# A change to a kernel

A Trainium2 kernel in raw Bass. Each change is traced through the code before it is run; then its result is given, and at the end why.

## The inputs

From the reference program:

~~~python
kernel_name = 'mk_decoder_preln_d1_seqx_r8_9f9217'
~~~

The reference program's inputs, by name, type and shape:

~~~text
x: float32 [128, 64, 128]
ctx_1024: float32 [128, 64, 128]
mask_Bx1xSxS2_bf0: bool [128, 1, 64, 64]
L0_attn_qkv_w: float32 [384, 128]
L0_attn_qkv_b: float32 [384]
L0_attn_out_w: float32 [128, 128]
L0_attn_out_b: float32 [128]
L0_xattn_wq_w: float32 [128, 128]
L0_xattn_wq_b: float32 [128]
L0_xattn_wk_w: float32 [128, 128]
L0_xattn_wk_b: float32 [128]
L0_xattn_wv_w: float32 [128, 128]
L0_xattn_wv_b: float32 [128]
L0_xattn_wo_w: float32 [128, 128]
L0_xattn_wo_b: float32 [128]
L0_xattn_ln_g: float32 [128]
L0_xattn_ln_b: float32 [128]
L0_ffn_centroids: float32 [8, 128]
L0_ffn_ln_g: float32 [8, 128]
L0_ffn_ln_b: float32 [8, 128]
L0_ffn_w1: float32 [8, 512, 128]
L0_ffn_b1: float32 [8, 512]
L0_ffn_w2: float32 [8, 128, 512]
L0_ffn_b2: float32 [8, 128]
~~~

## The kernel

This version passes the check below. Parts that the changes do not touch are left out, as marked.

~~~python
from contextlib import ExitStack
import numpy as np
import concourse.bass as bass
from concourse import mybir
FP32 = mybir.dt.float32
F32R = mybir.dt.float32r
BF16 = mybir.dt.bfloat16
I32 = mybir.dt.int32
U32 = mybir.dt.uint32
ALU = mybir.AluOpType
ACT = mybir.ActivationFunctionType
AX = mybir.AxisListType
P = 128
D = 128
H, HD = 16, 8
SQ = 64
J = 2
TG = J * P
E, F = 8, 512
FC = F // P
# ... lines 21 to 24 left out
C_M, C_V, C_RS, C_A, C_R, C_C, C_AL, C_ID = range(D, D + 8)
# ... lines 26 to 28 left out
    def at(self, n, name):
        if isinstance(n, int):
            n = min(n, self.total - 1)
        return n * len(self.names) + (self.names.index(name) + 1)
    def done(self, name):
        assert self.names[self.next] == name, (self.names[self.next], name)
        self.next = (self.next + 1) % len(self.names)
        return self.sem, 1
# ... lines 37 to 42 left out
    def done(self, name):
        return self.piece[name].done(name)
# ... lines 45 to 49 left out
        self.par = c % 2
# ... lines 51 to 54 left out
class Block:
# ... lines 56 to 63 left out
    def on(self, k):
        return Block(self.c + k, self.it, self.step)
# ... lines 66 to 70 left out
        if alone or eng.engine in (mybir.EngineType.Pool, mybir.EngineType.SP):
# ... lines 72 to 74 left out
def wait(eng, steps, n, name, alone=False):
    if isinstance(steps, Stage):
        steps = steps.piece[name]
    wait_for(eng, steps.sem, steps.at(n, name), alone)
def wait_dma(eng, sems, g, count=1):
    wait_for(eng, sems[g.par], (g.half + 1) * (16 * count))
def decoder_kernel(nc, x, ctx, mask, wself, wcross, bcol, brow, cent, w1t, lngb, b1c, w2t, b2r,
# ... lines 82 to 84 left out
    NT = T // P
# ... lines 86 to 92 stand in the diff
    c_rows = ctx.rearrange("b s d -> (b s) d")
# ... lines 94 to 97 left out
    with es:
# ... lines 99 to 106 left out
        wcx = sb("wcx", [P, 4 * D + E])
        wc = wcx[:, 0:4 * D].rearrange("p (i d) -> p i d", i=4)
        WOX = wcx[:, 3 * D:4 * D + E]
        bc = sb("bc", [P, 6])
        br = sb("br", [P, 6, D])
        BO, BO2, LNG, LNB = (br[:, i, :] for i in range(4))
        gc = sb("gc", [P, 2 * E])
# ... lines 114 to 116 left out
        orow = sb("orow", [P, 2 * D + 3 * E])
        kr = orow[:, 2 * D:2 * D + 3 * E]
        woT = sb("woT", [P, P])
# ... lines 120 to 125 left out
        identf = cf[:, o:o + P]
# ... lines 127 to 149 left out
        ones_b = sb("ones_b", [P, P], BF16)
        bkv = sb("bkv", [P, 2 * D], BF16)
        bo = sb("bo", [P, 2 * D + 3 * E], BF16)
# ... lines 153 to 157 left out
        mean_m = sb("mean_m", [P, P])
        bvx = sb("bvx", [P, P])
        w1 = sb("w1", [P, E, F])
        w2 = sb("w2", [P, E, FC, D])
        gb = sb("gb", [P, 2, E])
        b1 = sb("b1", [P, E, FC])
        b2 = sb("b2", [P, E, D])
# ... lines 165 to 168 left out
        xT = two("xT", [P, TG])
# ... lines 170 to 176 left out
        mt = two("mt", [P, J, 2, 4, 4], BF16)
# ... lines 178 to 180 left out
        on = two("on", [P, J, 2, 8, HD])
# ... lines 182 to 185 left out
        x1 = two("x1", [P, J, D])
        xn1 = two("xn1", [P, J, D + 3 * E])
        xT1 = two("xT1", [P, TG])
        q2 = two("q2", [P, TG])
        kv2 = two("kv2", [P, J, 2, D])
        mt2 = two("mt2", [P, 2, J, SQ])
        av = two("av", [P, TG])
        y1 = two("y1", [P, J, D + 3 * E])
# ... lines 194 to 215 left out
        cnt = sb("cnt", [P, E])
# ... lines 217 to 240 left out
        pri = sb("pri", [P, E], I32)
# ... lines 242 to 244 left out
        xh = two("xh", [P, D])
        bs = [sb(f"bs{i}", [P, D]) for i in range(RB)]
        xhT = two("xhT", [P, P])
        w1b = two("w1b", [P, F])
        hT = two("hT", [P, FC, P])
        yb = two("yb", [P, D])
        yo = [sb(f"yo{i}", [P, D]) for i in range(4)]
        quad = es.enter_context(nc.psum_tensor("quad", [P, 4, 512], FP32))
# ... lines 253 to 262 stand in the diff
        pe_s = stage_steps("pe_scores_for_max", "s0 s1 s2 s3 | m")
        pe_a = stage_steps("pe_attention", "s0 s1 s2 s3 | p0 | p1")
        pe_t = stage_steps("pe_cross", "cT | out | KV | xT | gram | Q2 | A | o2")
# ... lines 266 to 268 left out
        ac_a = stage_steps("act_exp", "e0 | e1")
        ac_t = stage_steps("act_cross", "cT | kv | n | xT | Q2 | A | s0 s1")
# ... lines 271 to 275 left out
        dv_t = stage_steps("dve_cross", "x1 | b0 b1 a0 a1 | mt | y1")
        dv_r = stage_steps("dve_route", "w0 w1 | b0 b1 a0 a1 | ab | af | g | i0 i1 | f | o | al | rk | tot | pr | sl | si")
# ... lines 278 to 299 left out
        s_part = sem("setup_output_bias")
        s_kv = sem("setup_key_value_bias")
# ... lines 302 to 305 left out
        s_pads = sem("pad_rows_known")
# ... lines 307 to 314 left out
        ffn = {k: Steps(sem(f"ffn_{k}"), k, NBLK) for k in
# ... lines 316 to 318 left out
        def wait_b(eng, kind, n):
            wait(eng, ffn[kind], n, kind)
# ... lines 321 to 323 left out
            wait_for(eng, d_o[b.c % 4], b.quarter * 16)
# ... lines 325 to 331 stand in the diff
        def rounds(one, count, early=None):
# ... lines 333 to 336 left out
        BANK = {
# ... lines 338 to 356 left out
            "values_keys0": bank[5],
            "values_keys1": bank[6],
# ... lines 359 to 374 stand in the diff
        @block.sync
        def _(sp):
            i1 = 4 * SQ + D + P
            def late_loads(i):
                if i == 0:
                    for dst, src in ((cf[:, i1:cf.shape[1]], consts[:, i1:cf.shape[1]]), (nqf[:, :], negq),
                                     (nkf[:, :], negk)):
                        sp.dma_start(dst, src).then_inc(d_const, 16)
# ... lines 383 to 454 left out
        def _(pe):
# ... lines 456 to 461 left out
            BEFORE = {
# ... lines 463 to 488 left out
                "values": [(dv_t, "y1", -4), (dv_s, "x", -2), (ac_t, "Q2", -4), (ac_t, "xT", -4),
# ... lines 490 to 505 stand in the diff
            }
            setup = {"bank": None}
            def free(g, use):
                if (use, g.n - NG) in DRAIN:
                    stage, name, n = DRAIN[use, g.n - NG]
                    wait(pe, stage, NG + n, name)
                    return
                if setup["bank"] is not None and BANK[use] is setup["bank"]:
                    pe.wait_ge(s_part, 1)
# ... lines 515 to 517 left out
            def constants():
                pe.wait_ge(d_bias, 16 * N_BIAS)
                pe.wait_ge(s_masks, 1)
                to = SETUP
# ... lines 522 to 598 left out
            def weighted(g, h_):
# ... lines 600 to 603 left out
                to = BANK["weighted"].rearrange("p (j a r q) -> p j a r q", j=J, a=2, r=4)
# ... lines 605 to 611 left out
            def ctx_turned(g):
# ... lines 613 to 618 left out
                for j in range(J):
                    last = tr(BANK["ctx_turned"][:, j * P:(j + 1) * P], cin[g.par][:, j, :], identf)
# ... lines 621 to 630 stand in the diff
                    mm(at("projected", g)[:, 0:J * D], ones_b[:, :], bo[:, 0:D].unsqueeze(1).broadcast_to((P, J, D)),
                       start=True, stop=False)
                wait(pe, dv_a, g.n, "tr")
# ... lines 634 to 638 left out
            def x1_turned(g):
                wait(pe, ac_t, g.n, "n")
# ... lines 641 to 656 stand in the diff
                    mm(BANK["cross_keys_values"], ones_b[:, :], bkv[:, :].unsqueeze(1).broadcast_to((P, J, 2 * D)),
# ... lines 658 to 663 left out
            def cross_queries(g):
# ... lines 665 to 671 stand in the diff
                free(g, "values_keys0")
# ... lines 673 to 682 left out
            def attended(g):
# ... lines 684 to 693 left out
                last.then_inc(*pe_t.done("A"))
# ... lines 695 to 712 stand in the diff
                wait(pe, dv_r, g.n, "o")
                free(g, "ranks")
# ... lines 715 to 739 left out
            def expert(b):
                if b.c == NB1:
                    pe.wait_ge(s_tab, 2)
                return nc.tensor.value_load(bti[0:1, 0, bass.ds(b.n, 1)], min_val=0, max_val=E - 1)
# ... lines 744 to 751 stand in the diff
                    wait(pe, ac_a, NG - 1, "e1")
                if b.c == 1:
                    wait(pe, ac_t, NG - 3, "A")
                    wait(pe, dv_a, NG - 1, "ot")
                    wait(pe, dv_t, NG - 1, "mt")
                if b.c < 2:
                    wait_b(pe, "act_w1", b.n)
                wait_b(pe, "act_xT", b.n)
                for c in range(FC):
                    last = mm(HT[u][c // 2][:, (c % 2) * P:(c % 2 + 1) * P], w1b[u][:, c * P:(c + 1) * P],
                              xhT[u][:, :], start=True, stop=True)
                last.then_inc(*ffn["pe_h"].done("pe_h"))
# ... lines 764 to 778 stand in the diff
            g28, g29, g30, g31 = (Group(NG - k) for k in (4, 3, 2, 1))
# ... lines 780 to 788 stand in the diff
            transposed(Block(2))
            for c in range(1, NBLK + 1):
# ... lines 791 to 793 left out
                if c < NBLK:
                    e1 = expert(Block(c))
# ... lines 796 to 819 stand in the diff
            act, cp = nc.scalar.activation, nc.scalar.copy
# ... lines 821 to 862 left out
            def max_high(g):
# ... lines 864 to 867 left out
                act(mt[g.par][:, :, 0, :, :], mx[g.par][:, :, :].rearrange("p r (j i) -> p j r i", i=4), ACT.Copy,
                    scale=-1.0).then_inc(*ac_f.done("hi"))
# ... lines 870 to 887 left out
            def norm_x1(g):
                wait(ac, pe_t, g.n - 2, "xT")
                wait(ac, dv_t, g.n - 2, "y1")
                wait(ac, po_t, g.n, "mr")
                for j in range(J):
                    last = act(xn1[g.par][:, j, 0:D], x1[g.par][:, j, :], ACT.Identity, scale=rs["T"][g.par][:, j:j + 1],
                               bias=mr[g.par][:, j:j + 1])
                last.then_inc(*ac_t.done("n"))
            def x1_turned(g):
# ... lines 897 to 908 stand in the diff
                wait(ac, pe_t, g.n, "A")
                cp(av[g.par][:, :], at("attended", g)[:, 0:TG]).then_inc(*ac_t.done("A"))
            def squares(g):
                wait(ac, po_t, g.n - 2, "eps2")
                wait(ac, dv_t, g.n, "y1")
# ... lines 914 to 916 left out
            def token_ids(g):
# ... lines 918 to 920 left out
                cp(pay[g.par][:, :, C_ID].bitcast(I32), tok_i[:, g.n * J:(g.n + 1) * J]).then_inc(*ac_r.done("id"))
            def exp_affinity(g):
                wait(ac, dv_r, g.n - 2, "al")
                wait(ac, po_r, g.n, "z")
                act(ea[g.par][:, :], zn[g.par][:, :], ACT.Exp, scale=-1.0).then_inc(*ac_r.done("ea"))
                wait(ac, ac_r, g.n, "ea")
                act(ea1[g.par][:, :], ea[g.par][:, :], ACT.Copy, bias=1.0).then_inc(*ac_r.done("al1"))
                wait(ac, po_r, g.n, "mr")
# ... lines 929 to 935 stand in the diff
                wait_b(ac, "pe_h", b.n)
                for c in range(2):
                    last = act(hT[u][:, c, :], HT[u][0][:, c * P:(c + 1) * P], ACT.Relu,
                               bias=b1[:, bass.ds(e, 1), c])
                last.then_inc(*ffn["act_relu"].done("act_relu"))
# ... lines 941 to 948 left out
            def base(b):
# ... lines 950 to 952 left out
                act(bs[q][:, :], rb[q][:, 0:D], ACT.Identity, scale=rb[q][:, C_R:C_R + 1],
                    bias=rb[q][:, C_C:C_C + 1]).then_inc(*ffn["act_base"].done("act_base"))
            def first_two(b):
                ac.wait_ge(d_late, 16 * N_LATE)
                ac.wait_ge(d_weights, 16 * N_WEIGHTS)
                ac.wait_ge(s_tab, 1)
# ... lines 959 to 966 stand in the diff
                stage(g, 5, attended)
# ... lines 968 to 989 left out
            g28, g29, g30, g31 = (Group(NG - k) for k in (4, 3, 2, 1))
            def step(b, e0, last):
# ... lines 992 to 994 left out
                if e2 is not None:
                    stage_w1(b.on(2), e2)
                    turned(b.on(2), e2)
                return e2
# ... lines 999 to 1034 stand in the diff
            v = nc.vector
            def stats(stage, g, src, dst, key, b, a):
                for j in range(J):
                    v.bn_stats(stat[key][g.par][:, j, :], src(j)).then_inc(*stage.done(f"{b}{j}"))
# ... lines 1039 to 1041 left out
            def identities():
# ... lines 1043 to 1054 left out
                for h_ in range(2):
                    at = slice(64 * h_, 64 * h_ + 64)
                    last = v.tensor_copy(ii[at, :, :], identf[at, at].unsqueeze(1).broadcast_to((64, 2, SQ)))
                last.then_inc(s_zero, 1)
            def picks():
                v.memset(pick[64:128, :, :, :], 0.0).then_inc(s_zero, 1)
                dv.wait_ge(s_zero, 5)
                for b in range(2):
                    at = slice(64 + 32 * b, 96 + 32 * b)
# ... lines 1064 to 1068 left out
                for c in range(2):
                    at = slice(64 * c, 64 * c + 64)
                    v.tensor_copy(headmask64[at, :], headmask[at, 64 * c:64 * c + 64])
                dv.wait_ge(s_pool, 2)
                for k in range(2):
                    v.memset(ohb[k][:, J, :], 0.0)
                    v.memset(xn1[k][:, :, D:D + 3 * E], 0.0)
# ... lines 1076 to 1092 stand in the diff
                dv.wait_ge(done, at + 6)
# ... lines 1094 to 1101 stand in the diff
                v.tensor_reduce(row_mean[:, 1:2], BO2, AX.X, ALU.add).then_inc(s_mean, 1)
# ... lines 1103 to 1106 left out
                v.tensor_scalar(row_mean[:, :], row_mean[:, :], -1.0 / D, None, ALU.mult).then_inc(s_mean, 1)
                v.memset(kd[:, E:2 * E], 0.0)
                v.tensor_tensor(cT, cT, from_[:, 2 * D:2 * D + E], ALU.subtract).then_inc(s_gain, 1)
# ... lines 1110 to 1112 left out
                v.tensor_scalar(orow[:, D:2 * D], BO2, row_mean[:, 1:2], None, ALU.add).then_inc(s_part, 1)
                v.tensor_scalar(ln_c[:, 0:1], ln_c[:, 0:1], row_mean[:, 1:2], None, ALU.add)
                dv.wait_ge(s_gain, 1)
                v.tensor_scalar(kd[:, 2 * E:3 * E], cT, ln_c[:, 2:3], None, ALU.mult)
# ... lines 1117 to 1126 stand in the diff
                stats(dv_l, g, lambda j: xin[g.par][:, j, :], lambda j: mv["L"][g.par][:, j, :], "L", "b", "a")
# ... lines 1128 to 1185 left out
            def x1_sum(g):
                wait_dma(dv, d_xr, g)
                wait(dv, dv_r, g.n - 2, "w1")
                wait(dv, dv_t, g.n - 2, "a1")
                wait(dv, pe_t, g.n, "out")
                v.tensor_tensor(x1[g.par][:, :, :].rearrange("p j d -> p (j d)"), at("projected", g)[:, 0:TG],
                                xr[g.par][:, :, :].rearrange("p j d -> p (j d)"), ALU.add
                                ).then_inc(*dv_t.done("x1"))
            def stats_x1(g):
                wait(dv, dv_t, g.n, "x1")
                wait(dv, po_t, g.n - 2, "mr")
                stats(dv_t, g, lambda j: x1[g.par][:, j, :], lambda j: mv["T"][g.par][:, j, :], "T", "b", "a")
            def own_head(g):
                wait(dv, pe_t, g.n - 2, "A")
                wait(dv, pe_t, g.n, "gram")
                v.tensor_tensor(mt2[g.par][:, :, :, :],
                                side[:, 1:1 + 2, 0:J * SQ].rearrange("p b (j d) -> p b j d", d=SQ),
                                headmask64[:, :].unsqueeze(1).unsqueeze(1).broadcast_to((P, 2, J, SQ)), ALU.mult
                                ).then_inc(*dv_t.done("mt"))
            def y_sum(g):
# ... lines 1206 to 1208 left out
                wait(dv, dv_r, g.n - 2, "ab")
# ... lines 1210 to 1216 stand in the diff
                wait(dv, po_t, g.n, "x1b")
                wait(dv, po_t, g.n, "zg")
                wait(dv, po_t, g.n, "pow2")
                wait_dma(dv, d_s, g.back(2), J)
                for j in range(J):
                    v.scalar_tensor_tensor(pay[g.par][:, j, 0:D], yg[g.par][:, j, :], sc[g.par][:, j, 0:1],
                                           x1[g.par][:, j, :], ALU.mult, ALU.add).then_inc(*dv_r.done(f"w{j}"))
            def stats_x2(g):
                wait(dv, dv_r, g.n, "w1")
                stats(dv_r, g, lambda j: pay[g.par][:, j, 0:D], lambda j: pay[g.par][:, j, C_M:C_V + 1],
                      "R", "b", "a")
            def scaled_scores(g):
                wait(dv, dv_t, g.n, "y1")
                wait(dv, po_t, g.n, "pow2")
                wait(dv, dv_r, g.n - 2, "af")
                v.tensor_tensor(tm[g.par][:, :, :, :],
                                y1[g.par][:, :, D:D + 3 * E].rearrange("p j (a e) -> p j a e", e=E),
                                sc[g.par][:, :, :].unsqueeze(3).broadcast_to((P, J, 3, E)), ALU.mult
                                ).then_inc(*dv_r.done("ab"))
            def affinities(g):
                wait(dv, dv_r, g.n, "ab")
                wait(dv, dv_r, g.n - 2, "i1")
                v.tensor_reduce(af[g.par][:, :, :], tm[g.par][:, :, :, :].rearrange("p j a e -> p j e a"), AX.X,
                                ALU.add).then_inc(*dv_r.done("af"))
# ... lines 1241 to 1280 left out
            def alpha(g):
                wait(dv, ac_r, g.n, "al1")
                v.reciprocal(pay[g.par][:, :, C_AL], ea1[g.par][:, :]).then_inc(*dv_r.done("al"))
            def place(g):
                wait(dv, dv_r, g.n - 1, "tot")
                wait(dv, dv_r, g.n - 2, "sl")
                wait(dv, pe_r, g.n, "rank")
                v.tensor_tensor(rk[g.par][:, :, :], at("ranks", g)[:, 0:J * E].rearrange("p (j e) -> p j e", e=E),
                                cnt[:, :].unsqueeze(1).broadcast_to((P, J, E)), ALU.add
                                ).then_inc(*dv_r.done("rk"))
            def counted(g):
                wait(dv, dv_r, g.n, "rk")
                v.tensor_tensor(cnt[:, :], cnt[:, :], at("ranks", g)[:, J * E:(J + 1) * E], ALU.add
                                ).then_inc(*dv_r.done("tot"))
                if g.n == GT - 1:
                    wait(dv, dv_r, g.n, "tot")
                    dv.wait_ge(s_early, 1)
                    v.scalar_tensor_tensor(te[:, :], cnt[:, :], -float(P - 1), over[:, :], ALU.add, ALU.add
                                           ).then_inc(s_early, 1)
            def own_rank(g):
                wait(dv, dv_r, g.n, "rk")
                wait(dv, dv_r, g.n, "o")
                v.tensor_tensor(rk[g.par][:, :, :], rk[g.par][:, :, :], ohb[g.par][:, 0:J, :], ALU.mult
                                ).then_inc(*dv_r.done("pr"))
            def slots(g):
                wait(dv, dv_r, g.n, "pr")
                wait(dv, dv_r, g.n - 2, "si")
                v.tensor_reduce(slf[g.par][:, :], rk[g.par][:, :, :], AX.X, ALU.add).then_inc(*dv_r.done("sl"))
            def slot_numbers(g):
                wait(dv, dv_r, g.n, "sl")
                wait_dma(dv, d_s, g.back(2), J)
                v.tensor_scalar(sli[g.par][:, :], slf[g.par][:, :], 0.0, None, ALU.add).then_inc(*dv_r.done("si"))
            def one(g):
# ... lines 1314 to 1321 left out
                stage(g, 8, counted)
                stage(g, 8, slot_numbers)
# ... lines 1324 to 1329 stand in the diff
                stage(g, 5, x1_sum)
                stage(g, 5, stats_x1)
# ... lines 1332 to 1340 left out
            def early_table(k):
                one_ = (P, NB1, E)
                g1, n1 = geb[:, 0:NB1, :], gnb[:, 0:NB1, :]
                if k == 0:
                    v.tensor_tensor(upto[:, :, :], iota8.unsqueeze(2).broadcast_to((P, E, E)),
# ... lines 1346 to 1354 stand in the diff
                    v.tensor_tensor(below[:, :, :], upto[:, :, :], full[:, :].unsqueeze(1).broadcast_to((P, E, E)),
                                    ALU.mult).then_inc(s_early, 1)
                    v.tensor_scalar(step_e[:, :], full[:, :], -float(P), float(CAP), ALU.mult, ALU.add)
                if k == 2:
# ... lines 1359 to 1361 left out
                    v.tensor_tensor(g1, blkno[:, 0:NB1].unsqueeze(2).broadcast_to(one_),
                                    cum1[:, :].unsqueeze(1).broadcast_to(one_), ALU.is_ge).then_inc(s_early, 1)
# ... lines 1364 to 1370 left out
                if k == 4:
# ... lines 1372 to 1376 left out
                    v.tensor_tensor(used[:, 1:E], least[:, 1:E], least[:, 0:E - 1], ALU.subtract).then_inc(s_early, 1)
                if k == 5:
                    dv.wait_ge(s_early, 12)
                    v.tensor_tensor(skip_e[:, :], used[:, 1:E + 1], used[:, 0:E], ALU.subtract).then_inc(s_early, 1)
                    v.tensor_scalar(used_0[:, :], used[:, 0:1], float(P), None, ALU.mult).then_inc(s_early, 1)
                    dv.wait_ge(s_early, 13)
                    v.tensor_scalar(skip_e[:, :], skip_e[:, :], float(P), float(CAP), ALU.mult, ALU.add)
# ... lines 1384 to 1395 stand in the diff
                if i == LOAD_AT + 4:
# ... lines 1397 to 1408 left out
            def last_table(k):
# ... lines 1410 to 1440 left out
                if k == 8:
                    dv.wait_ge(s_chain, 8)
                    v.tensor_tensor(bst[:, NB1:NBLK], bst[:, NB1:NBLK], row_2[:, :], ALU.add).then_inc(s_chain, 1)
                    v.tensor_scalar(bti[:, 0, NB1:NBLK], bex[:, NB1:NBLK], float(E - 1), None, ALU.min)
                if k == 9:
                    dv.wait_ge(s_chain, 9)
                    v.tensor_scalar(bti[:, 1, NB1:NBLK], bst[:, NB1:NBLK], float(E * CAP), None, ALU.min
                                    ).then_inc(s_tab, 1)
# ... lines 1449 to 1478 stand in the diff
            e1, e0 = expert(Block(0)), expert(Block(1))
# ... lines 1480 to 1527 stand in the diff
                    e0 = expert(Block(c + 1))
        @block.gpsimd
        def _(po):
# ... lines 1531 to 1577 left out
            def offset_x1(g):
                first(po, g, d_bias, 16 * N_BIAS)
                wait(po, dv_t, g.n, "a1")
                wait(po, ac_t, g.n, "n")
                v.tensor_tensor(x1[g.par][:, :, :], x1[g.par][:, :, :],
                                LNB.unsqueeze(1).broadcast_to((P, J, D)), ALU.add).then_inc(*po_t.done("x1b"))
# ... lines 1584 to 1593 left out
            def gain(g):
                wait(po, dv_r, g.n - 2, "w1")
                wait(po, dv_t, g.n, "y1")
                v.tensor_tensor(yg[g.par][:, :, :], y1[g.par][:, :, 0:D], LNG.unsqueeze(1).broadcast_to((P, J, D)),
                                ALU.mult).then_inc(*po_t.done("zg"))
# ... lines 1599 to 1608 left out
            def row_scalars(g):
                px = pay[g.par]
                if g.n == 0:
                    po.wait_ge(s_mask, 3)
                wait(po, po_r, g.n, "pow")
                v.tensor_tensor(px[:, :, C_R], pen[:, g.n * J:(g.n + 1) * J], px[:, :, C_RS], ALU.add
                                ).then_inc(*po_r.done("R"))
                v.tensor_tensor(px[:, :, C_C], px[:, :, C_M], px[:, :, C_RS], ALU.mult).then_inc(*po_r.done("mr"))
            def scaled_affinity(g):
                wait(po, ac_r, g.n - 2, "ea")
                wait(po, po_r, g.n, "pow")
                wait(po, dv_r, g.n, "g")
                v.tensor_tensor(zn[g.par][:, :], best[g.par][:, :], pay[g.par][:, :, C_RS], ALU.mult
                                ).then_inc(*po_r.done("z"))
# ... lines 1623 to 1657 left out
                ).then_inc(d_o[b.c % 4], 16)
# ... lines 1659 to 1697 stand in the diff
    t = nb * SQ
# ... lines 1699 to 1704 left out
    scale = 1.0 / np.sqrt(np.float64(HD))
# ... lines 1706 to 1717 left out
    earlier = np.arange(SQ)[None, :] < q[:, None]
# ... lines 1719 to 1758 left out
~~~

## The check

Each version is built for the chip and then run in the instruction-level simulator with its race detector on. The run must end, and the outputs must be finite and agree with the reference within bounds. A version can fail by a data race, a semaphore race, a deadlock, NaN or inf, wrong values, a read of memory that it has not written, or a refusal by the build. The simulator fills memory that was never written with NaN and refuses most reads of bytes that still belong to an earlier tile. The race detector takes semaphore waits and drains, with what follows from them, as order. Queue order serves between TensorE's matmuls and transposes, except in the row-tile case below; on another engine it does not order a compute instruction's write after an earlier compute instruction's read, whatever the distance. It also counts as data races, when nothing orders them, two engines on one PSUM bank and 32-partition quadrant, reads included; two matmuls from different row tiles of one tiling mode into one bank and quadrant; and two Pool instructions in which different Q7 cores both read or both write the same 16 partitions, the cores being counted from each operand's start partition. A wait on an engine's compute instruction covers its earlier compute instructions. Most reads of SBUF or PSUM bytes last written under another tensor's name are refused, padding included.

## Change 1, to the kernel above

~~~diff
--- before.py
+++ after.py
@@ -86,7 +86,7 @@
     NG = NT // J
     CAP = T + P
     NBLK = NT + E - 1
-    NB1, GT = 32, 20
+    NB1, GT = 38, 23
     NB2 = NBLK - NB1
     assert RB <= NB1 and NB1 * P <= GT * TG - E * (P - 1)
     x_rows = x.rearrange("b s d -> (b s) d")
@@ -253,10 +253,10 @@
         side = es.enter_context(nc.psum_tensor("side", [P, 4, 512], FP32))
         bank = [quad[:, i, :] for i in range(4)] + [side[:, i, :] for i in range(4)]
         M = bank[0:2]
-        XT = bank[0:2]
+        YB = bank[4:6]
         HT = [bank[2:4], bank[6:8]]
-        def YB(b):
-            return bank[5] if b.c < SHARED else bank[4 + b.c % 2]
+        def XT(b):
+            return bank[0] if b.c < SHARED else bank[b.c % 2]
         def stage_steps(name, pieces):
             return Stage(name, pieces, NG, sem)
         pe_f = stage_steps("pe_front", "xT | QK | V")
@@ -325,7 +325,7 @@
         block = es.enter_context(nc.Block())
         DEPTH = 8
         FIRST, TOTAL = DEPTH + 2, NG + DEPTH
-        SHARED = 20
+        SHARED = 28
         def stage(g, back, op, *args):
             if g.back(back).within(NG):
                 op(g.back(back), *args)
@@ -359,16 +359,16 @@
             "weighted": bank[7],
             "values": bank[4],
         }
-        MOVED = {"ranks": NG - 4, "projected": NG - 1, "attended": NG - 2}
+        MOVED = {"ranks": NG - 3, "projected": NG - 1, "attended": NG - 2, "x1_turned": NG - 2,
+                 "cross_queries": NG - 2, "cross_output": NG - 2}
         def at(use, g):
-            return bank[4] if use in MOVED and g.n >= MOVED[use] else BANK[use]
+            return bank[1] if use in MOVED and g.n >= MOVED[use] else BANK[use]
         N_CONST, N_BIAS, N_LATE, N_WEIGHTS = 3, 10, 4, 2 * E
         LOAD_AT, WEIGHTS_AT = 4, 10
-        KV_READY, OUT_READY, WHOLE = 8, 9, 3
+        KV_READY, OUT_READY, KV_WHOLE, OUT_WHOLE = 8, 9, 3, 4
         CT = 2
         SETUP = bank[5]
-        EARLY_AT = NG - 4
-        PARTS = 6
+        EARLY_AT = (NG - 4, NG - 1, NG, NG + 1, NG + 2, NG + 3)
         def first(eng, g, sem_, count):
             if g.n == 0:
                 eng.wait_ge(sem_, count)
@@ -490,16 +490,15 @@
                     (ac_f, "V1", -1)],
             }
             DRAIN = {
-                ("x1_turned", -2): (dv_t, "y1", -3),
-                ("ranks", -4): (ac_t, "xT", -2),
-                ("cross_queries", -2): (dv_r, "tot", -4),
-                ("projected", -1): (ac_t, "Q2", -2),
-                ("attended", -2): (dv_t, "x1", -1),
+                ("x1_turned", -2): (ac_a, "e0", -1),
+                ("cross_queries", -2): (ac_t, "xT", -2),
+                ("attended", -2): (ac_t, "Q2", -2),
                 ("cross_output", -2): (ac_t, "A", -2),
-                ("x1_turned", -1): (dv_t, "y1", -2),
+                ("projected", -1): (dv_t, "y1", -2),
+                ("ranks", -3): (dv_t, "x1", -1),
+                ("x1_turned", -1): (dv_r, "tot", -3),
                 ("cross_queries", -1): (ac_t, "xT", -1),
-                ("ranks", -3): (ac_t, "Q2", -1),
-                ("attended", -1): (dv_r, "tot", -3),
+                ("attended", -1): (ac_t, "Q2", -1),
                 ("cross_output", -1): (ac_t, "A", -1),
                 ("ranks", -2): (dv_t, "y1", -1),
                 ("ranks", -1): (dv_r, "tot", -2),
@@ -621,10 +620,10 @@
                 last.then_inc(*pe_t.done("cT"))
             def projected(g):
                 first(pe, g, s_part, 1)
-                if g.n == WHOLE:
+                if g.n == OUT_WHOLE:
                     pe.wait_ge(s_part, OUT_READY)
                 free(g, "projected")
-                if g.n < WHOLE:
+                if g.n < OUT_WHOLE:
                     mm(at("projected", g)[:, 0:J * D], mean_m[:, :], orow[:, 0:D].unsqueeze(1).broadcast_to((P, J, D)),
                        start=True, stop=False)
                 else:
@@ -641,16 +640,16 @@
                 free(g, "x1_turned")
                 if g.n == 0:
                     wait(pe, ac_t, CT, "cT")
-                    mm(BANK["x1_turned"][:, TG:TG + E], woT[:, :], gc[:, 0:E], start=True, stop=True)
-                for j in range(J):
-                    last = tr(BANK["x1_turned"][:, j * P:(j + 1) * P], xn1[g.par][:, j, 0:D], identf)
+                    mm(at("x1_turned", g)[:, TG:TG + E], woT[:, :], gc[:, 0:E], start=True, stop=True)
+                for j in range(J):
+                    last = tr(at("x1_turned", g)[:, j * P:(j + 1) * P], xn1[g.par][:, j, 0:D], identf)
                 last.then_inc(*pe_t.done("xT"))
             def cross_keys_values(g):
                 first(pe, g, d_bias, 16 * N_BIAS)
-                if g.n == WHOLE:
+                if g.n == KV_WHOLE:
                     pe.wait_ge(s_kv, KV_READY)
                 free(g, "cross_keys_values")
-                if g.n < WHOLE:
+                if g.n < KV_WHOLE:
                     mm(BANK["cross_keys_values"], mean_m[:, :], br[:, 4:6, :].rearrange("p a d -> p (a d)").unsqueeze(1).broadcast_to((P, J, 2 * D)),
                        start=True, stop=False)
                 else:
@@ -665,7 +664,7 @@
                 first(pe, g, s_part, 1)
                 wait(pe, ac_t, g.n, "xT")
                 free(g, "cross_queries")
-                mm(BANK["cross_queries"][:, 0:TG], wc[:, 0, :], xT1[g.par][:, :], start=True, stop=True
+                mm(at("cross_queries", g)[:, 0:TG], wc[:, 0, :], xT1[g.par][:, :], start=True, stop=True
                    ).then_inc(*pe_t.done("Q2"))
             def values_keys(g):
                 wait(pe, ac_t, g.n, "kv")
@@ -695,18 +694,18 @@
             def cross_output(g):
                 free(g, "cross_output")
                 W = D + 3 * E
-                if g.n < WHOLE:
-                    mm(BANK["cross_output"][:, 0:J * W], mean_m[:, :], orow[:, D:D + W].unsqueeze(1).broadcast_to((P, J, W)),
+                if g.n < OUT_WHOLE:
+                    mm(at("cross_output", g)[:, 0:J * W], mean_m[:, :], orow[:, D:D + W].unsqueeze(1).broadcast_to((P, J, W)),
                        start=True, stop=False)
                 else:
-                    mm(BANK["cross_output"][:, 0:J * W], ones_b[:, :], bo[:, D:D + W].unsqueeze(1).broadcast_to((P, J, W)),
+                    mm(at("cross_output", g)[:, 0:J * W], ones_b[:, :], bo[:, D:D + W].unsqueeze(1).broadcast_to((P, J, W)),
                        start=True, stop=False)
                 for j in range(J):
-                    mm(BANK["cross_output"][:, j * W + D:j * W + D + 2 * E], xT1[g.par][:, j * P:(j + 1) * P],
+                    mm(at("cross_output", g)[:, j * W + D:j * W + D + 2 * E], xT1[g.par][:, j * P:(j + 1) * P],
                        gc[:, :], start=False, stop=False)
                 wait(pe, ac_t, g.n, "A")
                 for j in range(J):
-                    last = mm(BANK["cross_output"][:, j * W:j * W + D + E], av[g.par][:, j * P:(j + 1) * P], WOX,
+                    last = mm(at("cross_output", g)[:, j * W:j * W + D + E], av[g.par][:, j * P:(j + 1) * P], WOX,
                               start=False, stop=j == J - 1)
                 last.then_inc(*pe_t.done("o2"))
             def ranks(g):
@@ -744,8 +743,12 @@
             def transposed(b):
                 if b.c == 0:
                     wait(pe, ac_a, NG - 1, "e0")
+                if 0 < b.c <= SHARED:
+                    wait_b(pe, "act_xT", b.n - 1)
+                if b.c == SHARED + 1:
+                    wait(pe, dv_r, NG - 1, "tot")
                 wait_b(pe, "dve_xh", b.n)
-                tr(XT[b.c % 2][:, 0:P], xh[b.c % 2][:, :], identf).then_inc(*ffn["pe_xT"].done("pe_xT"))
+                tr(XT(b)[:, 0:P], xh[b.c % 2][:, :], identf).then_inc(*ffn["pe_xT"].done("pe_xT"))
             def hidden(b):
                 u = b.c % 2
                 if b.c == 0:
@@ -764,15 +767,13 @@
             def second(b, e):
                 u = b.c % 2
                 if b.c == 0:
-                    wait(pe, dv_t, NG - 1, "mt")
-                if b.c == SHARED:
-                    wait(pe, dv_r, NG - 1, "tot")
-                if 0 < b.c <= SHARED:
-                    wait_b(pe, "dve_yb", b.n - 1)
+                    wait(pe, dv_t, NG - 3, "y1")
+                if b.c == 1:
+                    wait(pe, dv_r, NG - 4, "tot")
                 wait_b(pe, "act_relu", b.n)
                 wait_b(pe, "dve_relu", b.n)
                 for c in range(FC):
-                    last = mm(YB(b)[:, 0:D], hT[u][:, c, :], w2[:, bass.ds(e, 1), c, :],
+                    last = mm(YB[u][:, 0:D], hT[u][:, c, :], w2[:, bass.ds(e, 1), c, :],
                               start=c == 0, stop=c == FC - 1)
                 last.then_inc(*ffn["pe_y"].done("pe_y"))
             rounds(one, NG + 4)
@@ -780,9 +781,9 @@
             pe.wait_ge(s_tab, 1)
             e1 = expert(Block(0))
             transposed(Block(0))
-            transposed(Block(1))
             x1_turned(g30)
             ranks(g28)
+            transposed(Block(1))
             hidden(Block(0))
             cross_queries(g30)
             hidden(Block(1))
@@ -796,24 +797,24 @@
                 if c + 2 < NBLK:
                     transposed(Block(c + 2))
                 if c == 1:
-                    projected(g31)
-                if c == 2:
                     attended(g30)
                 if c == 3:
                     cross_output(g30)
                 if c == 5:
-                    x1_turned(g31)
-                if c == 6:
-                    cross_queries(g31)
+                    projected(g31)
                 if c == 7:
                     ranks(g29)
-                if c == 9:
+                if c == 10:
+                    x1_turned(g31)
+                if c == 12:
+                    cross_queries(g31)
+                if c == 14:
                     attended(g31)
-                if c == 10:
+                if c == 16:
                     cross_output(g31)
-                if c == 12:
+                if c == 18:
                     ranks(g30)
-                if c == 16:
+                if c == 24:
                     ranks(g31)
         @block.scalar
         def _(ac):
@@ -897,12 +898,12 @@
                 wait(ac, pe_t, g.n - 2, "o2")
                 wait(ac, pe_t, g.n, "xT")
                 if g.n == 0:
-                    cp(wcx[:, 4 * D:4 * D + E], BANK["x1_turned"][:, TG:TG + E])
-                cp(xT1[g.par][:, :], BANK["x1_turned"][:, 0:TG]).then_inc(*ac_t.done("xT"))
+                    cp(wcx[:, 4 * D:4 * D + E], at("x1_turned", g)[:, TG:TG + E])
+                cp(xT1[g.par][:, :], at("x1_turned", g)[:, 0:TG]).then_inc(*ac_t.done("xT"))
             def cross_queries(g):
                 wait(ac, pe_t, g.n - 2, "A")
                 wait(ac, pe_t, g.n, "Q2")
-                act(q2[g.par][:, :], BANK["cross_queries"][:, 0:TG], ACT.Identity, bias=bc[:, 4:5]
+                act(q2[g.par][:, :], at("cross_queries", g)[:, 0:TG], ACT.Identity, bias=bc[:, 4:5]
                     ).then_inc(*ac_t.done("Q2"))
             def attended(g):
                 wait(ac, pe_t, g.n - 2, "o2")
@@ -929,7 +930,7 @@
                 act(pay[g.par][:, :, C_C], pay[g.par][:, :, C_C], ACT.Copy, scale=-1.0).then_inc(*ac_r.done("neg"))
             def turned(b, e):
                 wait_b(ac, "pe_xT", b.n)
-                act(xhT[b.c % 2][:, :], XT[b.c % 2][:, 0:P], ACT.Identity, scale=gb[:, 0, bass.ds(e, 1)],
+                act(xhT[b.c % 2][:, :], XT(b)[:, 0:P], ACT.Identity, scale=gb[:, 0, bass.ds(e, 1)],
                     bias=gb[:, 1, bass.ds(e, 1)]).then_inc(*ffn["act_xT"].done("act_xT"))
             def relu(b, e):
                 u = b.c % 2
@@ -959,8 +960,6 @@
                 e0, e1 = expert(b), expert(b.on(1))
                 stage_w1(b, e0)
                 stage_w1(b.on(1), e1)
-                turned(b, e0)
-                turned(b.on(1), e1)
                 return e0, e1
             def one(g):
                 stage(g, 0, norm_x)
@@ -999,36 +998,38 @@
             attended(g29)
             exp(g31, 0)
             exp(g31, 1)
+            e0, e1 = first_two(Block(0))
             norm_x1(g30)
+            turned(Block(0), e0)
+            x1_turned(g30)
+            turned(Block(1), e1)
             squares(g29)
             token_ids(g29)
-            e0, e1 = first_two(Block(0))
-            x1_turned(g30)
+            cross_queries(g30)
             exp_affinity(g28)
-            cross_queries(g30)
             for c in range(NBLK):
                 e0, e1 = e1, step(Block(c), e0, NBLK)
                 if c == 2:
                     attended(g30)
-                if c == 3:
-                    norm_x1(g31)
-                if c == 4:
+                if c == 5:
                     squares(g30)
                     token_ids(g30)
-                if c == 5:
+                if c == 7:
                     exp_affinity(g29)
+                if c == 9:
+                    norm_x1(g31)
+                if c == 11:
                     x1_turned(g31)
-                if c == 6:
+                if c == 13:
                     cross_queries(g31)
-                if c == 9:
+                if c == 14:
+                    exp_affinity(g30)
+                if c == 15:
                     attended(g31)
-                if c == 10:
-                    exp_affinity(g30)
-                if c == 11:
+                if c == 18:
                     squares(g31)
-                if c == 13:
                     token_ids(g31)
-                if c == 16:
+                if c == 24:
                     exp_affinity(g31)
         @block.vector
         def _(dv):
@@ -1076,17 +1077,19 @@
                     for b in range(2):
                         last = v.memset(vau[k][64 * b:64 * b + 64, :, :, 16 * b + HD:16 * b + HD + 1], 1.0)
                 last.then_inc(s_vec, 1)
-            def in_parts(src, to, k, done):
+            def in_parts(src, to, k, done, second):
                 own = slice(k * 2 * D, k * 2 * D + src.shape[1])
                 p0, p1, p2 = (part[i][:, own] for i in range(3))
                 r1, r2 = (rest[i][:, own] for i in range(2))
                 at = 1 if done is s_part else 0
-                v.tensor_copy(p0, src).then_inc(done, 1)
-                dv.wait_ge(done, at + 1)
-                v.tensor_tensor(r1, src, p0, ALU.subtract).then_inc(done, 1)
-                dv.wait_ge(done, at + 2)
-                v.tensor_copy(p1, r1).then_inc(done, 1)
-                v.tensor_scalar(to, p0, identf[:, 0:1], None, ALU.mult).then_inc(done, 1)
+                if not second:
+                    v.tensor_copy(p0, src).then_inc(done, 1)
+                    dv.wait_ge(done, at + 1)
+                    v.tensor_tensor(r1, src, p0, ALU.subtract).then_inc(done, 1)
+                    dv.wait_ge(done, at + 2)
+                    v.tensor_copy(p1, r1).then_inc(done, 1)
+                    v.tensor_scalar(to, p0, identf[:, 0:1], None, ALU.mult).then_inc(done, 1)
+                    return
                 dv.wait_ge(done, at + 4)
                 v.tensor_tensor(r2, r1, p1, ALU.subtract).then_inc(done, 1)
                 v.scalar_tensor_tensor(to, p1, identf[:, 1:2], to, ALU.mult, ALU.add).then_inc(done, 1)
@@ -1094,8 +1097,8 @@
                 v.tensor_copy(p2, r2).then_inc(done, 1)
                 dv.wait_ge(done, at + 7)
                 v.scalar_tensor_tensor(to, p2, identf[:, 2:3], to, ALU.mult, ALU.add).then_inc(done, 1)
-            def key_value_bias():
-                in_parts(br[:, 4:6, :].rearrange("p a d -> p (a d)"), bkv[:, :], 0, s_kv)
+            def key_value_bias(second):
+                in_parts(br[:, 4:6, :].rearrange("p a d -> p (a d)"), bkv[:, :], 0, s_kv, second)
             def centred():
                 dv.wait_ge(d_bias, 16 * N_BIAS)
                 v.tensor_reduce(row_mean[:, 0:1], wc[:, 3, :], AX.X, ALU.add)
@@ -1117,10 +1120,15 @@
                 v.tensor_scalar(gc[:, 0:E], cT, ln_c[:, 1:2], None, ALU.mult).then_inc(s_gain, 1)
                 dv.wait_ge(s_gain, 2)
                 v.tensor_scalar(kd[:, 0:E], gc[:, 0:E], ln_c[:, 0:1], None, ALU.mult).then_inc(s_gain, 1)
-            def output_bias():
+            def output_bias(second):
                 dv.wait_ge(s_part, 1)
                 dv.wait_ge(s_turn, 1)
-                in_parts(orow[:, :], bo[:, :], 1, s_part)
+                in_parts(orow[:, :], bo[:, :], 1, s_part, second)
+            def bias_parts(i):
+                if i in (5, 6):
+                    key_value_bias(i == 6)
+                if i in (7, 8):
+                    output_bias(i == 8)
             def stats_x(g):
                 wait(dv, po_l, g.n - 2, "eps")
                 wait_dma(dv, d_x, g)
@@ -1210,7 +1218,7 @@
                 wait(dv, ac_t, g.n, "n")
                 wait(dv, pe_t, g.n, "o2")
                 v.tensor_tensor(y1[g.par][:, :, :].rearrange("p j d -> p (j d)"),
-                                BANK["cross_output"][:, 0:J * (D + 3 * E)],
+                                at("cross_output", g)[:, 0:J * (D + 3 * E)],
                                 xn1[g.par][:, :, :].rearrange("p j d -> p (j d)"), ALU.add
                                 ).then_inc(*dv_t.done("y1"))
             def x2_sum(g):
@@ -1324,6 +1332,9 @@
                 stage(g, 8, alpha)
                 stage(g, 7, x2_sum)
                 stage(g, 7, scaled_scores)
+                bias_parts(g.c)
+                if g.c in EARLY_AT:
+                    early_table(EARLY_AT.index(g.c))
                 stage(g, 4, max_by_head)
                 stage(g, 7, affinities)
                 stage(g, 7, stats_x2)
@@ -1346,9 +1357,9 @@
                                     iota8.unsqueeze(1).broadcast_to((P, E, E)), ALU.is_ge)
                     v.tensor_scalar(row_k[:, :], blkno, float(P), None, ALU.mult)
                     v.memset(used[:, :], 0.0)
+                if k == 1:
                     dv.wait_ge(s_early, 2)
                     v.tensor_scalar(te[:, :], te[:, :], 7, None, ALU.logical_shift_right).then_inc(s_early, 1)
-                if k == 1:
                     dv.wait_ge(s_early, 3)
                     v.tensor_copy(full[:, :], te[:, :]).then_inc(s_early, 1)
                     dv.wait_ge(s_early, 4)
@@ -1384,12 +1395,6 @@
                     dv.wait_ge(s_early, 14)
                     v.tensor_scalar(row_2[:, :], row_k[:, 0:NB2], used_0[:, 0:1], None, ALU.add).then_inc(s_early, 1)
             def setup(i):
-                if i == 5:
-                    key_value_bias()
-                if i == 6:
-                    output_bias()
-                if EARLY_AT <= i < EARLY_AT + PARTS:
-                    early_table(i - EARLY_AT)
                 if i == LOAD_AT + 5:
                     v.tensor_scalar(over[:, :], iota8, -float(CAP), float(P - 1), ALU.mult, ALU.add
                                     ).then_inc(s_early, 1)
@@ -1449,30 +1454,86 @@
             def finish(b, e):
                 u, q = b.c % 2, b.c % RB
                 wait_b(dv, "pe_y", b.n)
-                v.tensor_tensor(yb[u][:, :], YB(b)[:, 0:D], b2[:, bass.ds(e, 1), :], ALU.add
+                v.tensor_tensor(yb[u][:, :], YB[u][:, 0:D], b2[:, bass.ds(e, 1), :], ALU.add
                                 ).then_inc(*ffn["dve_yb"].done("dve_yb"))
                 wait_b(dv, "dve_yb", b.n)
                 wait_b(dv, "act_base", b.n)
                 wait_out(dv, b)
                 v.scalar_tensor_tensor(yo[b.c % 4][:, :], yb[u][:, :], rb[q][:, C_AL:C_AL + 1], bs[q][:, :],
                                        ALU.mult, ALU.add).then_inc(*ffn["dve_yo"].done("dve_yo"))
-            def second_residual(g):
-                x2_sum(g)
-                scaled_scores(g)
-                affinities(g)
-                stats_x2(g)
             def chosen(g):
                 largest(g)
                 largest_at(g)
                 first_of_them(g)
                 choose(g)
-            def placed(g):
-                place(g)
-                counted(g)
-                own_rank(g)
-                slots(g)
-                slot_numbers(g)
             g28, g29, g30, g31 = (Group(NG - k) for k in (4, 3, 2, 1))
+            def leftovers(c):
+                if c == 1:
+                    own_rank(g28)
+                    slots(g28)
+                    slot_numbers(g28)
+                    alpha(g28)
+                if c == 2:
+                    x2_sum(g29)
+                    scaled_scores(g29)
+                    affinities(g29)
+                if c == 3:
+                    stats_x2(g29)
+                if c == 4:
+                    y_sum(g30)
+                if c == 5:
+                    chosen(g29)
+                if c == 6:
+                    x1_sum(g31)
+                if c == 7:
+                    stats_x1(g31)
+                if c == 8:
+                    place(g29)
+                    counted(g29)
+                    own_rank(g29)
+                if c == 9:
+                    slots(g29)
+                    slot_numbers(g29)
+                    alpha(g29)
+                if c == 10:
+                    x2_sum(g30)
+                    scaled_scores(g30)
+                    affinities(g30)
+                if c == 11:
+                    stats_x2(g30)
+                if c == 12:
+                    chosen(g30)
+                if c == 17:
+                    y_sum(g31)
+                if c == 19:
+                    place(g30)
+                    counted(g30)
+                    own_rank(g30)
+                if c == 20:
+                    slots(g30)
+                    slot_numbers(g30)
+                    alpha(g30)
+                if c == 21:
+                    x2_sum(g31)
+                    scaled_scores(g31)
+                    affinities(g31)
+                if c == 22:
+                    stats_x2(g31)
+                if c == 23:
+                    chosen(g31)
+                if c == 25:
+                    place(g31)
+                    counted(g31)
+                    own_rank(g31)
+                    wait(dv, dv_r, g31.n, "tot")
+                    v.tensor_copy(pri[:, :], cnt[:, :]).then_inc(s_pads, 1)
+                if c == 26:
+                    slots(g31)
+                    slot_numbers(g31)
+                    alpha(g31)
+                if 26 <= c < 31:
+                    last_table(2 * (c - 26))
+                    last_table(2 * (c - 26) + 1)
             dv.wait_ge(d_late, 16 * N_LATE)
             rows_in(Block(0))
             rows_in(Block(1))
@@ -1480,48 +1541,17 @@
             weighted_turned(g31)
             inverse(g31)
             rows_in(Block(2))
-            placed(g28)
+            place(g28)
+            counted(g28)
             turned_back(g31)
             rows_in(Block(3))
-            alpha(g28)
             relu(Block(0), e1)
             for c in range(1, NBLK + 1):
-                if c == 2:
-                    second_residual(g29)
-                    x1_sum(g31)
-                    stats_x1(g31)
-                if c == 4:
-                    y_sum(g30)
-                    chosen(g29)
-                if c == 7:
-                    second_residual(g30)
-                if c == 8:
-                    placed(g29)
-                    alpha(g29)
-                if c == 9:
-                    chosen(g30)
-                if c == 11:
-                    y_sum(g31)
-                if c == 13:
-                    placed(g30)
-                    alpha(g30)
-                if c == 14:
-                    second_residual(g31)
-                if c == 15:
-                    chosen(g31)
-                if c == 17:
-                    placed(g31)
-                    wait(dv, dv_r, g31.n, "tot")
-                    v.tensor_copy(pri[:, :], cnt[:, :]).then_inc(s_pads, 1)
-                    alpha(g31)
-                if 18 <= c < 23:
-                    last_table(2 * (c - 18))
                 if c + 3 < NBLK:
                     rows_in(Block(c + 3))
                 if c < NBLK:
                     relu(Block(c), e0)
-                if 18 <= c < 23:
-                    last_table(2 * (c - 18) + 1)
+                leftovers(c)
                 finish(Block(c - 1), e1)
                 e1 = e0
                 if c + 1 < NBLK:
@@ -1659,39 +1689,42 @@
             g28, g29, g30, g31 = (Group(NG - k) for k in (4, 3, 2, 1))
             divide(g31)
             std_y(g29)
-            scatter_rows(g28)
+            offset_x1(g30)
             for c in range(NBLK):
                 if c == 1:
+                    scatter_rows(g28)
+                if c == 3:
+                    std_x2(g29)
+                if c == 4:
+                    row_scalars(g29)
+                if c == 5:
+                    gain(g30)
+                    scaled_affinity(g29)
+                if c == 6:
+                    std_y(g30)
+                if c == 7:
                     std_x1(g31)
-                    offset_x1(g30)
-                if c == 2:
-                    std_x2(g29)
-                if c == 3:
-                    scaled_affinity(g29)
-                    row_scalars(g29)
-                if c == 4:
-                    gain(g30)
-                    std_y(g30)
+                if c == 9:
+                    scatter_rows(g29)
+                if c == 11:
+                    std_x2(g30)
                     offset_x1(g31)
-                if c == 7:
-                    std_x2(g30)
-                if c == 8:
-                    scatter_rows(g29)
-                if c == 9:
+                if c == 12:
+                    row_scalars(g30)
+                if c == 13:
                     scaled_affinity(g30)
-                    row_scalars(g30)
-                if c == 11:
+                if c == 17:
                     gain(g31)
-                if c == 12:
+                if c == 19:
                     std_y(g31)
-                if c == 13:
+                if c == 20:
                     scatter_rows(g30)
-                if c == 14:
+                if c == 22:
                     std_x2(g31)
-                if c == 15:
+                if c == 23:
+                    row_scalars(g31)
                     scaled_affinity(g31)
-                    row_scalars(g31)
-                if c == 17:
+                if c == 26:
                     scatter_rows(g31)
                 scatter(Block(c))
 def _constants(nb):
~~~

### Trace

1. The diff in order.
- Constants: NB1 32→38 and GT 20→23, so NB2 shrinks. XT becomes bank 0 while b.c < 28, then bank[c%2]. YB becomes banks 4 and 5. SHARED 20→28.
- MOVED/at(): bank 1, with x1_turned, cross_queries and cross_output of g30/g31 added; ranks moves only from g29. WHOLE splits into 3 and 4. EARLY_AT becomes a tuple.
- DRAIN is rewritten. PE projected, x1_turned, cross_queries and cross_output use at(). transposed gains act_xT and tot waits; second loses dve_yb and gets y1/tot waits. The PE tail is re-timed.
- ACT: reads go through at() and XT(b), `turned` leaves first_two, and the tail is re-timed.
- DVE: in_parts is halved, bias_parts and early_table run inside one(g), and leftovers(c) is spread out. The Pool tail is re-timed.

2. Numbers. g28..g31 as NG-4..NG-1 fit NG=32, NT=64 and NBLK=71. The assert needs 38·128=4864 ≤ 23·256−8·127=4872, which holds. NB2 goes 39→33. `geb[:, 0:NB1, :]` and `gnb` now need 38 entries where 32 were used. Their allocation is left out; if they were sized by NB2, 38 would exceed 33. The printed lines do not settle this, so it stays as a risk.

3. Early table. `over` brings s_early to 1 in round 9. counted(22) is stage 8, round 30, and brings it to 2. EARLY_AT is 28, 31, 32, 33, 34, 35. Part 0 in round 28 no longer waits; it writes upto, row_k and used. Part 1 in round 31 waits for 2, then takes 3 and 4. Waiting on s_early 3 and 4 covers the earlier upto write before `below` reads it. Round 35 exists for DVE: x1(30), which the tail does not repeat, is 30+5. The order is kept.

4. Bias halves. s_kv: the first half makes increments 1..4; the second waits 4, makes 5 and 6, waits 6, makes 7, waits 7, makes 8. KV_READY=8 matches. s_part starts at 1, so it ends at 9=OUT_READY. Could projected(4) block DVE before round 8 delivers it? DVE x1_sum(4) is round 9, after bias_parts(8). The key/value second half comes in round 6, ahead of that round's `max_by_head`. The PE stage of cross_keys_values is left out, but nothing printed before bias_parts in round 6 needs group 3.

5. Bank 1 on PE. x1_turned(30) waits e0(31), the same wait that frees bank 0 for transposed(0) and formerly freed bank 1 for transposed(1). Then:
- cross_queries(30) waits xT(30), attended(30) waits Q2(30), cross_output(30) waits A(30).
- projected(31) waits y1(30), ranks(29) waits x1(31), x1_turned(31) waits tot(29).
- cross_queries(31), attended(31) and cross_output(31) wait xT, Q2 and A of 31.
- ranks(30) waits y1(31), ranks(31) waits tot(30).
Each wait names the last reader of the preceding use. Block 29 is the first XT on bank 1, and `b.c == SHARED + 1` waits tot(31). Every reader switched to at() on the same threshold.

6. Bank 0. Blocks 1..28 wait act_xT(b−1), so one bank is enough. Block 30 follows 28 with no explicit wait. hidden(28) waits act_xT(28), and the prologue puts hidden(1) before transposed(2), so hidden(28) precedes transposed(30). This closes on the printed prologue and the unchanged loop pattern.

7. Does YB lose its protection with dve_yb removed? second(b) waits dve_relu(b). DVE runs relu(c), leftovers(c), finish(c−1), so relu(b) comes after finish(b−2), which read the same bank. For second(0), dve_relu(0) also lies after counted(28) and turned_back(31), and act_relu(0) after ACT's bank reads in the prologue. y1(29) and tot(28) are therefore covered too. No PSUM overlap appears.

8. ranks(28) has lost its DRAIN entry and falls to a BEFORE list that is left out. Could that name a later event? at() clamps integers to the last group. An x1(+3) entry would mean x1(31), after this point; in steady rounds it would also put ranks(g) after DVE x1_sum(g+3), which DVE runs after place(g), a cycle. So such an entry cannot exist in the working rounds.

9. Prologue cycle test. PE: transposed(0), x1_turned(30), ranks(28), transposed(1), hidden(0), cross_queries(30). ACT: first_two, norm_x1(30), turned(0), x1_turned(30), turned(1), squares(29), cross_queries(30). transposed(1) needs turned(0), which needs transposed(0). x1_turned on PE needs n(30), which precedes turned(0), and e0(31), which transposed(0) already waits for. DVE place(28) needs rank(28), and both row blocks were prepared before it. Pool offset_x1(30) waits n(30) and holds up nothing in this chain. No cycle.

10. Tail, first trips. Pool item c follows scatter(c−1), hence DVE loop c. Thus DVE leftovers(m) may wait only on Pool items up to m−1. Pool 1 scatters 28 after DVE 1 slots. DVE 3 stats → Pool 3 std_x2 → Pool 4 scalars; DVE 5 chosen → Pool 5 z → ACT 7 → DVE 9 alpha. PE 3 → DVE 4 y1(30) → PE 5 → DVE 6 x1(31) → PE 7 → DVE 8. Pool 5 and 6 deliver zg and pow2 for DVE 10.

11. Middle and last trips. DVE 7 → Pool 7 → ACT 9 n(31) → PE 10 → ACT 11 → PE 12 → ACT 13 → PE 14 → ACT 15 → PE 16 → DVE 17 → ACT 18 → Pool 19 → DVE 21. DVE 23 chosen(31) → PE 24 rank and Pool 23 z → ACT 24; DVE 25 tot and DVE 26 alpha follow, then Pool 26 scatters. No leftover waits on a Pool item of its own number. transposed(c+2) waits turned(c+1) in ACT step c−1, behind ACT items up to c−2, whose PE items have gone.

12. Buffer reuse. x1_sum(31) waits w1(29), norm_x1(31) waits y1(29), and slot_numbers(31) waits the scatter of 29, issued at Pool 9. last_table runs in DVE loops 26..30, before DVE's expert(Block(38)) at loop 37 and ACT's at 36.

13. Pool now issues R/mr before z. The po_r piece string is left out; dv_r and ac_t give separately issued steps their own pieces, so a failed name assertion looks unlikely but is not excluded.

14. Forecast. The riskiest new access is moved work and XT sharing bank 1, closed by the DRAIN chain and the tot(31) wait at block 29. YB reuse is closed by dve_relu(b). What remains is the unseen table sizes and the piece order; no printed fault was found, so a pass is expected.

Verdict before the run: it passes the check (chance of passing: 72 in 100).

### Result

The version passed the check. It also gave the right result on a Trainium2 chip.

## Why change 1 passed

A near version failed with a data race:

~~~text
PsumBankConflict: PSUM bank conflict (core 0): Activation READ(quad) and the earlier PE WRITE(quad) both use PSUM bank 1, partitions 0-31, and nothing orders them: the earlier instruction is PE instruction #3711 and engine Activation is only synchronized with PE instructions through #3707.
Prior Instruction I-7557 :  PE Matmult wait:S[ffn_dve_xh]>=2 out=[dt.float32@quad_set+512:[[2048, 128], [1, 128]]] in=[dt.float32@cf_set+384:[[791, 128], [1, 128]], dt.float32@xh_1_set:[[128, 128], [1, 128]]] start_tensor_calc=True stop_tensor_calc=True is_transpose=True tile_size=(128, 128) tile_position=(0, 0)  update:S[ffn_pe_xT]++1
[cut]
~~~

From that version to this one:

~~~diff
--- before.py
+++ after.py
@@ -254,6 +254,8 @@
         bank = [quad[:, i, :] for i in range(4)] + [side[:, i, :] for i in range(4)]
         M = bank[0:2]
-        XT, YB = bank[0:2], bank[4:6]
+        YB = bank[4:6]
         HT = [bank[2:4], bank[6:8]]
+        def XT(b):
+            return bank[0] if b.c < SHARED else bank[b.c % 2]
         def stage_steps(name, pieces):
             return Stage(name, pieces, NG, sem)
@@ -324,4 +326,5 @@
         DEPTH = 8
         FIRST, TOTAL = DEPTH + 2, NG + DEPTH
+        SHARED = 28
         def stage(g, back, op, *args):
             if g.back(back).within(NG):
@@ -360,5 +363,5 @@
                  "cross_queries": NG - 2, "cross_output": NG - 2}
         def at(use, g):
-            return bank[1][:, P:512] if use in MOVED and g.n >= MOVED[use] else BANK[use]
+            return bank[1] if use in MOVED and g.n >= MOVED[use] else BANK[use]
         N_CONST, N_BIAS, N_LATE, N_WEIGHTS = 3, 10, 4, 2 * E
         LOAD_AT, WEIGHTS_AT = 4, 10
@@ -741,6 +744,10 @@
                 if b.c == 0:
                     wait(pe, ac_a, NG - 1, "e0")
+                if 0 < b.c <= SHARED:
+                    wait_b(pe, "act_xT", b.n - 1)
+                if b.c == SHARED + 1:
+                    wait(pe, dv_r, NG - 1, "tot")
                 wait_b(pe, "dve_xh", b.n)
-                tr(XT[b.c % 2][:, 0:P], xh[b.c % 2][:, :], identf).then_inc(*ffn["pe_xT"].done("pe_xT"))
+                tr(XT(b)[:, 0:P], xh[b.c % 2][:, :], identf).then_inc(*ffn["pe_xT"].done("pe_xT"))
             def hidden(b):
                 u = b.c % 2
@@ -924,5 +931,5 @@
             def turned(b, e):
                 wait_b(ac, "pe_xT", b.n)
-                act(xhT[b.c % 2][:, :], XT[b.c % 2][:, 0:P], ACT.Identity, scale=gb[:, 0, bass.ds(e, 1)],
+                act(xhT[b.c % 2][:, :], XT(b)[:, 0:P], ACT.Identity, scale=gb[:, 0, bass.ds(e, 1)],
                     bias=gb[:, 1, bass.ds(e, 1)]).then_inc(*ffn["act_xT"].done("act_xT"))
             def relu(b, e):
~~~

The riskiest place is bank 1. Leftover g29..g31 work goes there through `return bank[1] if use in MOVED and g.n >= MOVED[use]`, while the expert blocks also transpose into PSUM. `return bank[0] if b.c < SHARED else bank[b.c % 2]` keeps blocks 0..28 on bank 0. Block 29 is the first on bank 1, behind `wait(pe, dv_r, NG - 1, "tot")`. That is the last read of ranks(31). On bank 0, `wait_b(pe, "act_xT", b.n - 1)` orders each transpose through block 28 after the previous read.

The near version split bank 1 by columns: transposes in 0..127, leftovers in `bank[1][:, P:512]`. Its message names a PE transpose at `quad_set+512`, from `xh_1_set`, waiting `S[ffn_dve_xh]>=2`. That is transposed(Block(1)) on bank 1. Activation was ordered with PE only through #3707, and the write is #3711. The message does not name the ACT read; it is likely `x1_turned(g30)`, whose latest PE wait is for its own group's "xT", issued before transposed(Block(1)).

The deciding rule is in the message and in the Trainium skill's PSUM page: two engines on one bank and 32-partition quadrant conflict even on disjoint columns. The page measured such collisions on trn2; the near version on the chip is not run.

The trace in hindsight. The forecast was right. Step 5 decided it, with the ordered bank 1 chain and block 29 behind tot(31); step 6 covers bank 0. The trace did not state that disjoint columns of one bank still conflict, the point on which the near version failed, though its reasoning by whole banks fits that rule. Steps 2, 4, 6, 8 and 13 rested partly on left-out lines: the `geb`/`gnb` sizes, the cross_keys_values stage, the PE loop order, the BEFORE entry for ranks, and the po_r pieces. The pass settles these doubts for the simulator: 38 entries fit, no piece name assertion fired, and ranks(28) neither raced nor deadlocked. The correct chip result was reported separately.

To carry over. When leftover work is moved into a PSUM bank that another pipeline uses, check order per bank and 32-partition quadrant, since disjoint columns do not separate engines. Then find the wait on the last reader before the other pipeline's first use of that bank.
